# A change to a kernel

A Trainium2 kernel in raw Bass. Each change is traced through the code before it is run; then its result is given, and at the end why.

## The inputs

The reference program's inputs, by name, type and shape:

~~~text
x: float32 [1, 1024, 128]
ctx_1024: float32 [1, 6404, 128]
mask_BxSxS2_bk1: bool [1, 1024, 6404]
L0_xattn_Wq: float32 [128, 128]
L0_xattn_bq: float32 [128]
L0_xattn_Wk: float32 [128, 128]
L0_xattn_bk: float32 [128]
L0_xattn_Wv: float32 [128, 128]
L0_xattn_bv: float32 [128]
L0_xattn_Wo: float32 [128, 128]
L0_xattn_bo: float32 [128]
L0_ffn_gate_w: float32 [8, 128]
L0_ffn_w1: float32 [512, 8, 128]
L0_ffn_b1: float32 [8, 512]
L0_ffn_w2: float32 [128, 8, 512]
L0_ffn_b2: float32 [8, 128]
~~~

## The kernel

This version passes the check below. Parts that the changes do not touch are left out, as marked.

~~~python
import concourse.bass as bass
from concourse import mybir
from contextlib import ExitStack
F32 = mybir.dt.float32
BF16 = mybir.dt.bfloat16
U8 = mybir.dt.uint8
U16 = mybir.dt.uint16
I32 = mybir.dt.int32
U32 = mybir.dt.uint32
ACT = mybir.ActivationFunctionType
ALU = mybir.AluOpType
AX = mybir.AxisListType
P = 128
S, D, H = 1024, 128, 16
HD = D // H
S2 = 6404
E, F = 8, 512
QT = S // P
FT = F // P
T = -(-S2 // P)
PAD = T * P - S2
KW = T * P
SCALE = float(HD) ** -0.5
# ... lines 24 to 28 left out
XE = E + 1
# ... lines 30 to 32 left out
XS_CUTS = [(0, 2), (2, 8), (8, 16), (16, NT)]
WST = 1032
COMBOS = [(0, 0), (1, 0), (2, 0), (0, 1), (1, 1), (0, 2), (1, 2)]
# ... lines 36 to 38 left out
G = H // 2
CHUNKS = -(-T // 4)
BF16_ONES = 1.0 + 0x3F80 / 2.0 ** 23
BOUND = 40.0
CTX_CUTS = [(1, 12), (12, 24), (24, 36), (36, T)]
def build(nc, x, ctx_in, mask, Wq, bq, Wk, bk, Wv, bv, Wo, bo, gate_w, w1, b1, w2, b2, out):
    with ExitStack() as es:
# ... lines 46 to 54 left out
        ctx_sb = sb("ctx_sb", [P, T, D], F32)
# ... lines 56 to 62 left out
        bk_turned = sb("bk_turned", [1, D], F32)
        gateT = sb("gateT", [P, XE], F32)
        gx = sb("gx", [P, QT, XE], F32)
        b1T = sb("b1T", [P, E, FT], F32)
        b2_sb = sb("b2_sb", [E, D], F32)
        w1T = sb("w1T", [P, E, FT, P], F32)
        w2T = sb("w2T", [P, E, FT, D], F32)
        brow = sb("brow", [1, 4, D], F32)
        ones = sb("ones", [P, 512], F32)
        ident = sb("ident", [P, P], F32)
        identb = sb("identb", [P, P], BF16)
        nbig = sb("nbig", [P, P], BF16)
        maskT = sb("maskT", [P, 2, S], BF16)
        stat = sb("stat", [P, 5, QT], F32)
        keys = sb("keys", [P, G, P], BF16)
        keys_in = sb("keys_in", [P, G, P], BF16)
# ... lines 79 to 83 left out
        bq_turned = sb("bq_turned", [1, D], F32)
        qk_col = sb("qk_col", [P, 3], F32)
        gate_mid = sb("gate_mid", [E, 1], F32)
        bv_all = sb("bv_all", [P, D], F32)
        norms = sb("norms", [H, 4], F32)
        bound = sb("bound", [1, 5], F32)
# ... lines 90 to 92 left out
        shift_rows = sb("shift_rows", [P, 1], F32)
        shift_col = sb("shift_col", [P, 1], F32)
        hot = sb("hot", [64, 64], F32)
        plan = sb("plan", [1, 72], I32)
# ... lines 97 to 106 left out
        qres = arenaA[:, 1024:2048]
        qparts = arenaA[:, 2048:3584].bitcast(BF16).rearrange("p (c q) -> p c q", c=3)
        ctxT = ctx_sb[:, :, :].rearrange("p t k -> p (t k)")
        early = w2T[:, :, :, :].rearrange("p e a d -> p (e a d)")
        xT = early[:, 0:1024]
# ... lines 112 to 118 left out
        bo_all = ext[:, D:2 * D]
# ... lines 120 to 124 left out
        cT = arenaC[:, 512:640]
# ... lines 126 to 128 left out
        csT = arenaC[:, 1472:1473]
        kparts = arenaC[:, 1152:1344].bitcast(BF16).rearrange("p (c k) -> p c k", c=3)
# ... lines 131 to 138 left out
        after = ctx_sb[:, :, :].rearrange("p t d -> p (t d)")
# ... lines 140 to 143 left out
        lgx = after[:, 1800:1800 + QT * XE].rearrange("p (t e) -> p t e", e=XE)
        soft = after[:, 1872:1872 + QT * XE].rearrange("p (t e) -> p t e", e=XE)
        ln = after[:, 1944:1944 + 6 * QT].rearrange("p (a t) -> p a t", a=6)
        squared = after[:, 2048:3072].rearrange("p (t d) -> p t d", d=D)
        ctxq = after[:, 3072:4096].rearrange("p (t d) -> p t d", d=D)
# ... lines 149 to 155 stand in the diff
        rowkey = arenaB[:, 1:4, :].rearrange("p a b -> p (a b)")
        pick = w1flat[:, 1632:3168].bitcast(BF16)
        squares = early[:, 2176:2688].bitcast(BF16).rearrange("p (b k) -> p b k", b=2)
# ... lines 159 to 183 left out
        bank = es.enter_context(nc.psum_tensor("bank", [P, 8, 512], F32))
        maskT_ps = bank[:, 7, :].bitcast(BF16)
        b6 = bank[:, 6, :]
        sizes = bank[:, 4:6, :].rearrange("p a (t h) -> p (a t) h", h=H)
# ... lines 188 to 195 left out
        ctx_in_s = [sem(f"ctx_in{k}") for k in range(len(CTX_CUTS))]
# ... lines 197 to 201 left out
        def _(sp):
# ... lines 203 to 209 left out
            def context(k):
                t0, t1 = CTX_CUTS[k]
# ... lines 212 to 246 left out
            partial = sp.value_load(plan[0:1, 66:67], min_val=0, max_val=T)
            general = sp.value_load(plan[0:1, 65:66], min_val=0, max_val=1)
# ... lines 249 to 277 left out
            sp.wait_ge(s["outs"], 16)
# ... lines 279 to 291 stand in the diff
            nc.gpsimd.tensor_copy(identb[:, :], ident[:, :]).then_inc(s["const"], 1)
            nc.gpsimd.memset(nbig[:, :], 0.0).then_inc(s["const"], 1)
            nc.gpsimd.memset(tri[:, :], 1.0).then_inc(s["const"], 1)
            pool.wait_ge(s["const"], 6)
            nc.gpsimd.affine_select(out=nbig[:, :], in_=nbig[:, :], compare_op=ALU.not_equal, fill=-BIG,
                                    base=0, pattern=[[-1, P]], channel_multiplier=1).then_inc(s["const"], 1)
            nc.gpsimd.affine_select(out=tri[:, :], in_=tri[:, :], compare_op=ALU.is_gt, fill=0.0,
                                    base=0, pattern=[[1, 64]], channel_multiplier=-1).then_inc(s["const"], 1)
            nc.gpsimd.iota(iota_s[:, :], [[1, 64]], base=0, channel_multiplier=0,
                           allow_small_or_imprecise_dtypes=True).then_inc(s["const"], 1)
            nc.gpsimd.iota(iota_p[:, :], [[0, 1]], base=0, channel_multiplier=1,
# ... lines 303 to 312 stand in the diff
            for j, (part, _) in enumerate(COMBOS):
                nc.gpsimd.iota(sources[:, part, :, :, 8 + HD * j:8 + HD * (j + 1)], [[2, G], [1, 2], [H, HD]], base=0, channel_multiplier=0,
                               allow_small_or_imprecise_dtypes=True).then_inc(s["rowkey"], 1)
            nc.gpsimd.memset(shift_rows[:, :], 0.0).then_inc(s["rowkey"], 1)
            pool.wait_ge(s["rowkey"], len(COMBOS) + 2)
            for w in range(2):
                nc.gpsimd.memset(shift_rows[64 * w:64 * w + 1, :], 1.0).then_inc(s["rowkey"], 1)
            nc.gpsimd.memset(ones_rows, BF16_ONES).then_inc(s["ones_in"], 1)
            pool.wait_ge(s["ones_in"], 1)
            for w in range(2):
                pool.dma_start(qS[64 * w:64 * w + 8, :, :].bitcast(F32),
                               ones_rows.rearrange("p (a q) -> p a q", a=1).broadcast_to([8, G, 512])).then_inc(s["qzero"], 16)
            for w in range(2):
                nc.gpsimd.memset(keys_in[64 * w:64 * w + 8, :, :].bitcast(F32), 0.0).then_inc(s["kzero"], 1)
                pool.wait_ge(s["kzero"], w + 1)
# ... lines 328 to 337 stand in the diff
                tile = pool.value_load(place, min_val=0, max_val=T - 1)
                pool.wait_ge(projected, before)
                nc.gpsimd.tensor_copy(cT[:, :], ctx_sb[:, bass.ds(tile, 1), :].rearrange("p a d -> p (a d)")).then_inc(cb, 1)
# ... lines 341 to 344 left out
            general = pool.value_load(plan[0:1, 65:66], min_val=0, max_val=1)
# ... lines 346 to 357 left out
            nc.gpsimd.iota(fill[:, :, ROW - 1].bitcast(I32), [[P, 3]], base=PAIRS, channel_multiplier=1).then_inc(s["fill"], 1)
# ... lines 359 to 369 stand in the diff
            pool.wait_ge(s["u_ps"], 2)
# ... lines 371 to 396 left out
            for j in range(NT):
                pool.wait_ge(s["yacc"], j + 2)
                nc.gpsimd.indirect_dma_start(ys_dram, bass.IndirectOffsetOnAxis(ap=xs_sb[:, j, ROW - 1:ROW].bitcast(U32), axis=0),
                                             ysb[:, j % 3, :], None).then_inc(y_out[j % 3], 16)
        def layer_norm(dve, xin, xout, scratch, done, sqrt_done):
            c = [0]
            def step(ins):
                c[0] += 1
# ... lines 405 to 413 stand in the diff
            dve.wait_ge(sqrt_done, 1)
# ... lines 415 to 423 stand in the diff
            nc.vector.tensor_tensor(res[0], src, dst[0], ALU.subtract).then_inc(chain, 1)
# ... lines 425 to 427 left out
            nc.vector.tensor_tensor(dst[2], res[0], dst[1], ALU.subtract).then_inc(chain, 1)
        @block.vector
        def _(dve):
# ... lines 431 to 435 left out
            at = {"and": 0, "or": 0}
            def ors(b, t0, t1):
                c0, c1 = MASK_CUTS[b]
                words = slice(c0 * P // 4, c1 * P // 4)
                for t in range(t0, t1):
                    dve.wait_ge(mask_in[b][t], 16)
                    if t > 1:
                        dve.wait_ge(s["and_"], at["and"])
                    nc.vector.scalar_tensor_tensor(and_acc[:, words], maskw[:, 0, words] if t == 1 else and_acc[:, words], 1, maskw[:, t, words],
                                                   ALU.logical_shift_left, ALU.bitwise_or).then_inc(s["and_"], 1)
                    at["and"] += 1
            def folds(b):
# ... lines 448 to 458 left out
                while w > 1:
# ... lines 460 to 465 left out
                    at["or"] += 1
                dve.wait_ge(s["and_"], at["and"])
                dve.wait_ge(s["or_"], at["or"])
                ab = and_acc[:, :].bitcast(U8).rearrange("p (t b) -> p t b", b=P)[:, c0:c1, 0:4]
                ob = or_acc.bitcast(U8).rearrange("p (t b) -> p t b", b=P)[:, c0:c1, 0:4]
                nc.vector.tensor_reduce(cnt4[:, 0, c0:c1], ab, axis=AX.X, op=ALU.add)
# ... lines 472 to 528 stand in the diff
                nc.vector.tensor_scalar(kparts[:, 0, :], kt, qk_col[:, 1:2], None, ALU.add).then_inc(kch, 1)
                dve.wait_ge(kch, i * 4 + 1)
                nc.vector.scalar_tensor_tensor(kres[:, 0, :], kt, qk_col[:, 1:2], kparts[:, 0, :], ALU.add, ALU.subtract).then_inc(kch, 1)
                dve.wait_ge(kch, i * 4 + 2)
                nc.vector.tensor_copy(kparts[:, 1, :], kres[:, 0, :]).then_inc(kch, 1)
                dve.wait_ge(kch, i * 4 + 3)
                nc.vector.tensor_tensor(kparts[:, 2, :], kres[:, 0, :], kparts[:, 1, :], ALU.subtract).then_inc(kch, 1)
            def key_copy(i, read, copied):
                dve.wait_ge(read, i * 16 * KEY_DMAS + 16 * KEY_DMAS)
                nc.vector.tensor_copy(keys[:, :, :].bitcast(F32), keys_in[:, :, :].bitcast(F32)).then_inc(copied, 1)
            def parts(i):
# ... lines 540 to 554 stand in the diff
                dve.sem_inc(s["m_red"], 2)
# ... lines 556 to 558 left out
                dve.wait_ge(s["bias"], 3)
                key_copy(0, s["m_kr"], s["m_kc"])
                with dve.Fori(0, n) as i:
                    for u in range(16):
# ... lines 563 to 566 left out
                        nc.vector.tensor_reduce(tmax[:, :, 4 * hh:4 * hh + 4, t], bank[:, 2 * hh:2 * hh + 2, :].rearrange("p w (g k) -> p w g k", k=P),
                                                axis=AX.X, op=ALU.max).then_inc(s["m_red"], 1)
# ... lines 569 to 598 left out
                nc.vector.tensor_copy(maskT[:, bass.ds(i % 2, 1), :], maskT_ps.rearrange("p (a q) -> p a q", a=1)).then_inc(s["mc"], 1)
# ... lines 600 to 611 left out
            nc.vector.tensor_copy(vsrow[:, :], bank[0:1, 7, 256:384]).then_inc(s["cs_sb"], 1)
            dve.wait_ge(s["cs_ps"], 2)
            nc.vector.tensor_copy(vsumB[:, :], bank[:, 7, 384:512]).then_inc(s["cs_sb"], 1)
# ... lines 615 to 631 left out
            partial = dve.value_load(plan[0:1, 66:67], min_val=0, max_val=T)
# ... lines 633 to 640 left out
            for hf in range(2):
# ... lines 642 to 644 left out
                flag, weight, inv, tmp = (after[:, 5120 + 64 * k:5120 + 64 * k + (512 if k == 3 else 64)] for k in range(4))
# ... lines 646 to 668 left out
            def step(ins):
                c[0] += 1
                ins.then_inc(s["gt"], 1)
                dve.wait_ge(s["gt"], c[0])
# ... lines 673 to 782 left out
            for k in range(2):
                dve.wait_ge(s["acc0" if k == 0 else "acc1"], 16)
                if k == 1:
                    dve.wait_ge(s["fin"], 1)
# ... lines 787 to 792 stand in the diff
            nc.scalar.activation(gate_c, gate_raw, ACT.Identity, bias=gate_mid[:, :]).then_inc(s["gmid"], 1)
            act.wait_ge(s["row_in"], 64)
            for row, flat in ((0, bq_turned), (1, bk_turned)):
                nc.scalar.activation(flat[:, :].rearrange("p (d h) -> p h d", h=H), brow[0:1, row, :].rearrange("p (h d) -> p h d", d=HD), ACT.Copy).then_inc(s["qk_rows"], 1)
            act.wait_ge(s["wt_ps"], 1)
            nc.scalar.activation(wT[:, 0:4, :], bank[:, 4, :].rearrange("p (a b) -> p a b", a=4), ACT.Copy).then_inc(s["wt_sb"], 1)
# ... lines 799 to 823 stand in the diff
                    w = min(512, KW - 512 * c)
                    act.wait_ge(s["cc_ps"], c + 1)
                    nc.scalar.activation(ctxT[:, 512 * c:512 * c + w], bank[:, c % 2, 0:w], ACT.Copy, accum_out=csums[:, c:c + 1]).then_inc(s["cc_sb"], 1)
                if c >= 1:
                    w = min(512, KW - 512 * (c - 1))
                    act.wait_ge(s["kk_ps"], c)
# ... lines 830 to 850 stand in the diff
                    act.wait_ge(s["qk"], i * 16 + u + 18)
                    act.wait_ge(s["pv"], i * 8 + u // 2 + 1)
                    nc.scalar.activation(probs[u % 8], bank[:, 2 * (u % 2):2 * (u % 2) + 2, :].rearrange("p a b -> p (a b)"),
                                         ACT.Exp, scale=SCALE).then_inc(s["ex"], 1)
            nc.scalar.preload_act_table(ACT.Sqrt)
            for hf in range(2):
# ... lines 857 to 877 left out
            for j in range(NT):
# ... lines 879 to 881 left out
                for a in range(FT):
                    last = nc.scalar.activation(hT[:, j % 2, a, :], bank[:, 2 + j % 2, a * P:(a + 1) * P],
                                                ACT.Gelu_apprx_tanh, bias=wst[:, j % 3, 1024 + a:1025 + a])
                last.then_inc(s["hact"], 1)
# ... lines 886 to 892 stand in the diff
            last.then_inc(s["wt_ps"], 1)
            pe.wait_ge(s["gmid"], 2)
            pe.wait_ge(s["b1_in"], 16)
            last = nc.tensor.transpose(bank[:, 5, 0:E], gate_c, ident[0:E, 0:E])
            for a in range(FT):
# ... lines 898 to 909 stand in the diff
                        last.then_inc(s["xnT_ps"], 1)
            def queries():
                pe.wait_ge(s["wk_sb"], 2)
                pe.wait_ge(s["xT_sb"], 2)
                for k in range(2):
                    last = mm(bank[:, 2 + k, :], wq_turned[:, :], xT[:, 512 * k:512 * k + 512], start=True, stop=True)
                last.then_inc(s["q_ps"], 1)
            def query_norms():
                pe.wait_ge(s["hs"], 1)
                pe.wait_ge(s["qsqr"], 2)
                for k in range(2):
# ... lines 921 to 946 stand in the diff
                        pe.wait_ge(s["sqr"], c - 2)
                    mm(bank[:, 6 + (c - 1) % 2, 0:w], wk_turned[:, :], ctxT[:, 512 * (c - 1):512 * (c - 1) + w], start=True, stop=True).then_inc(s["kk_ps"], 1)
                if c >= 2:
                    w = min(512, KW - 512 * (c - 2))
                    pe.wait_ge(s["sqr"], c - 1)
# ... lines 952 to 987 stand in the diff
                    last = nc.tensor.transpose(maskT_ps[:, t * P:(t + 1) * P], mbf[:, t, :], identb[:, :])
                last.then_inc(s["mt"], 1)
            def project_keys(i, cb):
                pe.wait_ge(cb, i + 1)
                return mm(b6[:, P:2 * P], wk_turned[:, :], cT[:, :], start=True, stop=True)
            def project_values():
                return mm(b6[:, 2 * P:3 * P], cT[:, :], wT[:, 2, :], start=True, stop=True)
            def project(i, cb, kv, values):
                last = project_keys(i, cb)
                if values:
                    last = project_values()
# ... lines 999 to 1007 stand in the diff
                pe.wait_ge(s["qr"], 64)
# ... lines 1009 to 1036 left out
                pe.wait_ge(s["kones"], 1)
                pe.sem_inc(s["pe_at"], 1)
# ... lines 1039 to 1055 stand in the diff
                if k == 0:
                    pe.wait_ge(s["vc"], i + 1)
                for j in range(4):
                    q = 512 * (j % 2)
                    last = mm(bank[32 * j:32 * j + 32, 4 + k % 2, :], vcur[:, 4 * (k // 2) + j, :],
                              probs[(2 * k + j // 2) % 8][:, q:q + 512], start=True, stop=True, tile_position=(0, 32 * j))
# ... lines 1062 to 1078 stand in the diff
            project(1, s["cb"], s["kv"], True)
            pe.wait_ge(s["cs_sb"], 2)
            pe.wait_ge(s["s2"], 1)
            mm(bank[:, 7, 384:512], ones[0:1, 0:P], vsrow[0:1, :], start=True, stop=False)
            mm(bank[:, 7, 384:512], s2row[0:1, :], brow[0:1, 2, :], start=False, stop=True).then_inc(s["cs_ps"], 1)
# ... lines 1084 to 1090 stand in the diff
                    if k == 3:
                        pe.wait_ge(s["vn"], i + 2)
                        project_keys(i + 2, s["cb"])
                    if k == 5:
                        project_values().then_inc(s["kv"], 1)
                    scores(i, (2 * k + 3) % 16, 2 * k + 3, i + (k == 7), hides)
# ... lines 1097 to 1103 stand in the diff
            with pe.If(n - partial):
                with pe.Fori(partial, n) as i:
                    tile_steps(i, False)
            def sums_turn(half):
                for t in range(4 * half, 4 * half + 4):
                    for gg in range(4):
# ... lines 1110 to 1158 left out
            first = {j0: k for k, (j0, _) in enumerate(XS_CUTS)}
# ... lines 1160 to 1207 left out
~~~

## The check

Each version is built for the chip and then run in the instruction-level simulator with its race detector on. The run must end, and the outputs must be finite and agree with the reference within bounds. A version can fail by a data race, a semaphore race, a deadlock, NaN or inf, wrong values, a read of memory that it has not written, or a refusal by the build. The simulator fills memory that was never written with NaN and refuses most reads of bytes that still belong to an earlier tile.

## Change 1, to the kernel above

~~~diff
--- before.py
+++ after.py
@@ -149,7 +149,7 @@
         ctxqT = after[:, 4096:5120]
         g = after[:, 5120:5888].rearrange("p (a b) -> p a b", a=12)
         epi_e = after[0:E, 3072:4096]
-        nmax = early[:, 2688:2720].rearrange("p (a h) -> p a h", a=2)
+        nmax = early[:, 2736:2784].rearrange("p (a h) -> p a h", a=3)
         csums = early[:, 2720:2720 + CHUNKS]
         q_squares = arenaA[:, 3584:4096].bitcast(BF16).rearrange("p (b k) -> p b k", b=2)
         ones_rows = arenaB[0:8, 0, 0:512]
@@ -279,13 +279,14 @@
         @block.gpsimd
         def _(pool):
             pool.dma_start(gate_raw[:, :], gate_w).then_inc(s["gate_in"], 16)
+            nc.gpsimd.memset(ident[:, :], 0.0).then_inc(s["const"], 1)
+            nc.gpsimd.memset(ctx_sb[:, 0, :], 0.0).then_inc(s["ctxpad"], 1)
             pool.dma_start(b1_raw[:, :], b1).then_inc(s["b1_in"], 16)
-            pool.dma_start(b2_sb[:, :], b2).then_inc(s["b2_in"], 16)
-            pool.dma_start(bo_all, bo.rearrange("(a n) -> a n", a=1).broadcast_to([P, D])).then_inc(s["b2_in"], 16)
-            nc.gpsimd.memset(ident[:, :], 0.0).then_inc(s["const"], 1)
             pool.wait_ge(s["const"], 1)
             nc.gpsimd.affine_select(out=ident[:, :], in_=ident[:, :], compare_op=ALU.not_equal, fill=1.0,
                                     base=0, pattern=[[-1, P]], channel_multiplier=1).then_inc(s["const"], 1)
+            pool.wait_ge(s["ctxpad"], 1)
+            pool.dma_start(ctx_sb[PAD:P, 0, :], ctx_in[0, 0:P - PAD, :]).then_inc(s["ctx_in"], 16)
             nc.gpsimd.memset(ones[:, :], 1.0).then_inc(s["const"], 1)
             nc.gpsimd.memset(gateT[:, E:XE], -1.0 / D).then_inc(s["gxr"], 1)
             pool.wait_ge(s["const"], 3)
@@ -303,10 +304,10 @@
                            allow_small_or_imprecise_dtypes=True).then_inc(s["const"], 1)
             nc.gpsimd.iota(iota_e[:, :], [[0, QT], [1, E]], base=0, channel_multiplier=0,
                            allow_small_or_imprecise_dtypes=True).then_inc(s["const"], 1)
+            pool.dma_start(b2_sb[:, :], b2).then_inc(s["b2_in"], 16)
+            pool.dma_start(bo_all, bo.rearrange("(a n) -> a n", a=1).broadcast_to([P, D])).then_inc(s["b2_in"], 16)
             nc.gpsimd.memset(mask_u8[:, :, 0:PAD], 1).then_inc(s["pad"], 1)
-            nc.gpsimd.memset(ctx_sb[:, 0, :], 0.0).then_inc(s["ctxpad"], 1)
-            pool.wait_ge(s["ctxpad"], 1)
-            pool.dma_start(ctx_sb[PAD:P, 0, :], ctx_in[0, 0:P - PAD, :]).then_inc(s["ctx_in"], 16)
+            pool.wait_ge(s["ln"], 5)
             nc.gpsimd.memset(rowkey, -1.0).then_inc(s["rowkey"], 1)
             pool.wait_ge(s["rowkey"], 1)
             sources = rowkey.rearrange("p (c g w r) -> p c g w r", c=3, g=G, w=2)
@@ -328,10 +329,11 @@
             nc.gpsimd.memset(vcur[:, :, :], 0.0).then_inc(s["vzero"], 1)
             pool.wait_ge(s["vzero"], 1)
             nc.gpsimd.memset(vcur[:, :, HD:HD + 1], 1.0).then_inc(s["vinit"], 1)
-            pool.wait_ge(s["cc_sb"], CHUNKS)
+            pool.wait_ge(s["q_sb"], 2)
+            nc.gpsimd.tensor_copy(qparts[:, 1, :], qres).then_inc(s["q_sb"], 1)
+            pool.wait_ge(s["q_sb"], 3)
+            nc.gpsimd.tensor_tensor(qparts[:, 2, :], qres, qparts[:, 1, :], ALU.subtract).then_inc(s["q_sb"], 1)
             pool.wait_ge(s["plan_ready"], 1)
-            first = pool.value_load(plan[0:1, 0:1], min_val=0, max_val=T - 1)
-            nc.gpsimd.tensor_copy(cT[:, :], ctx_sb[:, bass.ds(first, 1), :].rearrange("p a d -> p (a d)")).then_inc(s["cb"], 1)
             nc.gpsimd.memset(s2row[:, :], float(S2)).then_inc(s["s2"], 1)
             n = pool.value_load(plan[0:1, 64:65], min_val=1, max_val=T)
             def tile_in(place, cb, projected, before):
@@ -359,11 +361,11 @@
             with pool.Fori(1, n + 2) as i:
                 tile_in(plan[0:1, bass.ds(i, 1)], s["cb"], s["kv"], i)
             pool.wait_ge(s["qk_sb"], 2)
-            pool.wait_ge(s["ln"], 12)
+            pool.wait_ge(s["ln"], 11)
             pool.wait_ge(s["b2_in"], 32)
             nc.gpsimd.tensor_tensor(gx[:, :, 0:E], x_gate.rearrange("p (t e) -> p t e", e=E),
                                     stat[:, 4, :].rearrange("p (t a) -> p t a", a=1).broadcast_to([P, QT, E]), ALU.mult).then_inc(s["gxr"], 1)
-            nc.gpsimd.tensor_scalar(gx[:, :, E:XE], stat[:, 0, :].rearrange("p (t a) -> p t a", a=1), -1.0, None, ALU.mult).then_inc(s["gxr"], 1)
+            nc.gpsimd.tensor_scalar(gx[:, :, E:XE], stat[:, 0, :].rearrange("p (t a) -> p t a", a=1), -1.0 / D, None, ALU.mult).then_inc(s["gxr"], 1)
             pool.wait_ge(s["gxr"], 3)
             nc.gpsimd.tensor_tensor(gx[:, :, :], gx[:, :, :], bo_x.rearrange("p (a e) -> p a e", a=1).broadcast_to([P, QT, XE]), ALU.add).then_inc(s["gxr"], 1)
             nc.gpsimd.tensor_tensor(x_sb[:, :, :], x_sb[:, :, :], bo_all.rearrange("p (a d) -> p a d", a=1).broadcast_to([P, QT, D]), ALU.add).then_inc(s["gxr"], 1)
@@ -405,9 +407,9 @@
                 ins.then_inc(done, 1)
                 dve.wait_ge(done, c[0])
             mean, var, root, inv, t1 = (stat[:, k, :] for k in range(5))
+            col = lambda a: a.rearrange("p (t a) -> p t a", a=1).broadcast_to([P, QT, D])
             step(nc.vector.tensor_reduce(mean, xin, axis=AX.X, op=ALU.add))
-            step(nc.vector.tensor_scalar(mean, mean, 1.0 / D, None, ALU.mult))
-            step(nc.vector.tensor_tensor(xout, xin, mean.rearrange("p (t a) -> p t a", a=1).broadcast_to([P, QT, D]), ALU.subtract))
+            step(nc.vector.scalar_tensor_tensor(xout, col(mean), -1.0 / D, xin, ALU.mult, ALU.add))
             step(nc.vector.tensor_tensor(scratch, xout, xout, ALU.mult))
             step(nc.vector.tensor_reduce(var, scratch, axis=AX.X, op=ALU.add))
             step(nc.vector.tensor_scalar(var, var, 1.0 / D, EPS, ALU.mult, ALU.add))
@@ -415,9 +417,9 @@
             step(nc.vector.reciprocal(inv, root))
             step(nc.vector.tensor_tensor(t1, var, inv, ALU.mult))
             step(nc.vector.tensor_tensor(t1, t1, root, ALU.add))
-            step(nc.vector.tensor_scalar(t1, t1, 0.5, None, ALU.mult))
             step(nc.vector.reciprocal(inv, t1))
-            nc.vector.tensor_tensor(xout, xout, inv.rearrange("p (t a) -> p t a", a=1).broadcast_to([P, QT, D]), ALU.mult).then_inc(done, 1)
+            nc.vector.scalar_tensor_tensor(xout, xout, 2.0, col(inv), ALU.mult, ALU.mult).then_inc(done, 1)
+            nc.vector.tensor_scalar(t1, t1, 0.5, None, ALU.mult).then_inc(done, 1)
         def parts3(dve, dst, src, res, chain, base):
             nc.vector.tensor_copy(dst[0], src).then_inc(chain, 1)
             dve.wait_ge(chain, base + 1)
@@ -472,57 +474,67 @@
                 last = nc.vector.tensor_reduce(cnt4[:, 1, c0:c1], ob, axis=AX.X, op=ALU.add)
                 if b == len(MASK_CUTS) - 1:
                     last.then_inc(s["pl_sb"], 1)
+            dve.wait_ge(s["pad"], 1)
+            ors(0, 1, 2)
             dve.wait_ge(s["rowkey"], len(COMBOS) + 4)
             nc.vector.tensor_scalar(pick, rowkey, iota_p[:, :], None, ALU.is_equal).then_inc(s["pick"], 1)
+            ors(0, 2, 4)
             dve.wait_ge(s["qk_sb"], 1)
             dve.wait_ge(s["q_sb"], 1)
             nc.vector.scalar_tensor_tensor(qres, qp, qk_col[:, 0:1], qparts[:, 0, :], ALU.add, ALU.subtract).then_inc(s["q_sb"], 1)
-            dve.wait_ge(s["pad"], 1)
-            ors(0, 1, QT)
-            dve.wait_ge(s["q_sb"], 3)
-            nc.vector.tensor_tensor(qparts[:, 2, :], qres, qparts[:, 1, :], ALU.subtract).then_inc(s["q_sb"], 1)
+            ors(0, 4, QT)
             folds(0)
-            ors(1, 1, QT)
+            dve.wait_ge(s["kn_ps"], 8)
+            nc.vector.tensor_reduce(nmax[:, 1, :], sizes[:, 0:32, :].rearrange("p t h -> p h t"), axis=AX.X, op=ALU.max).then_inc(s["bd"], 1)
+            ors(1, 1, QT - 1)
+            dve.wait_ge(s["kb_ps"], 1)
+            nc.vector.tensor_copy(bv_all[:, :], bank[:, 3, P:2 * P]).then_inc(s["kb_sb"], 1)
             dve.wait_ge(s["kn_ps"], CHUNKS)
             nc.vector.tensor_reduce(nmax[:, 0, :], sizes[:, T:T + QT, :].rearrange("p t h -> p h t"), axis=AX.X, op=ALU.max).then_inc(s["bd"], 1)
-            nc.vector.tensor_reduce(nmax[:, 1, :], sizes[:, 0:T, :].rearrange("p t h -> p h t"), axis=AX.X, op=ALU.max).then_inc(s["bd"], 1)
+            nc.vector.tensor_reduce(nmax[:, 2, :], sizes[:, 32:T, :].rearrange("p t h -> p h t"), axis=AX.X, op=ALU.max).then_inc(s["bd"], 1)
+            ors(1, QT - 1, QT)
+            dve.wait_ge(s["bd_ps"], 1)
+            nc.vector.tensor_reduce(norms[:, 0:1], bank[0:H, 2, 0:P], axis=AX.X, op=ALU.max).then_inc(s["bd"], 1)
+            nc.vector.tensor_reduce(norms[:, 1:2], bank[0:H, 2, P:3 * P], axis=AX.X, op=ALU.max).then_inc(s["bd"], 1)
+            dve.wait_ge(s["bd"], 5)
+            nc.vector.tensor_tensor(norms[:, 2:3], norms[:, 0:1], norms[:, 1:2], ALU.mult).then_inc(s["bd"], 1)
             folds(1)
-            dve.wait_ge(s["kb_ps"], 1)
-            nc.vector.tensor_copy(bv_all[:, :], bank[:, 3, P:2 * P]).then_inc(s["kb_sb"], 1)
+            dve.wait_ge(s["bd_ps"], 2)
+            nc.vector.tensor_reduce(bound[:, 0:1], bank[0:1, 4, 0:H], axis=AX.X, op=ALU.max).then_inc(s["bd"], 1)
             dve.wait_ge(s["pl_ps"], 1)
             nc.vector.tensor_scalar(tcol[0:T, 0:1], b6[0:T, 0:1], 255.0 * 4 * P - 0.5, None, ALU.is_lt)
             nc.vector.tensor_scalar(tcol[0:T, 1:2], b6[0:T, 1:2], 0.5, None, ALU.is_lt).then_inc(s["pl_sb"], 1)
             dve.wait_ge(s["pl_sb"], 2)
             nc.vector.tensor_tensor(tcol[0:T, 2:3], tcol[0:T, 0:1], tcol[0:T, 1:2], ALU.subtract).then_inc(s["pl_sb"], 1)
-            nc.vector.tensor_reduce(csT[:, :], csums, axis=AX.X, op=ALU.add).then_inc(s["cs_sb"], 1)
-            dve.wait_ge(s["bd_ps"], 1)
-            nc.vector.tensor_reduce(norms[:, 0:2], bank[0:H, 2, 0:2 * P].rearrange("p (a k) -> p a k", a=2), axis=AX.X, op=ALU.max).then_inc(s["bd"], 1)
-            dve.wait_ge(s["bd"], 3)
-            nc.vector.tensor_tensor(norms[:, 2:3], norms[:, 0:1], norms[:, 1:2], ALU.mult).then_inc(s["bd"], 1)
+            dve.wait_ge(s["bd_sqrt"], 1)
+            nc.vector.tensor_scalar(bound[:, 2:3], bound[:, 1:2], BOUND / SCALE, None, ALU.is_le).then_inc(s["bd"], 1)
+            dve.wait_ge(s["bd"], 8)
+            nc.vector.tensor_scalar(plan[0:1, 65:66], bound[:, 2:3], -1.0, 1.0, ALU.mult, ALU.add).then_inc(s["bd"], 1)
+            nc.vector.scalar_tensor_tensor(bound[:, 3:4], bound[:, 1:2], -1.0, bound[:, 2:3], ALU.mult, ALU.mult).then_inc(s["bd"], 1)
             dve.wait_ge(s["pl_ps"], 2)
             nc.vector.tensor_tensor(tcol[0:T, 3:4], b6[0:T, 4:5], tcol[0:T, 1:2], ALU.mult).then_inc(s["pl_sb"], 1)
             dve.wait_ge(s["pl_sb"], 4)
             nc.vector.scalar_tensor_tensor(tcol[0:T, 4:5], b6[0:T, 3:4], tcol[0:T, 2:3], tcol[0:T, 3:4], ALU.mult, ALU.add).then_inc(s["pl_sb"], 1)
             dve.wait_ge(s["pl_sb"], 5)
             nc.vector.tensor_scalar(hot[0:T, :], iota_s[0:T, :], tcol[0:T, 4:5], tcol[0:T, 0:1], ALU.is_equal, ALU.mult).then_inc(s["pl_sb"], 1)
-            dve.wait_ge(s["bd_ps"], 2)
-            nc.vector.tensor_reduce(bound[:, 0:1], bank[0:1, 4, 0:H], axis=AX.X, op=ALU.max).then_inc(s["bd"], 1)
+            dve.wait_ge(s["bd_row"], 1)
+            dve.wait_ge(s["rowkey"], len(COMBOS) + 4)
+            nc.vector.tensor_tensor(shift_col[:, :], bank[:, 4, 64:65], shift_rows[:, :], ALU.mult).then_inc(s["bias"], 1)
+            dve.wait_ge(s["bd"], 10)
             dve.wait_ge(s["pl_ps"], 3)
             nc.vector.tensor_copy(plan[0:1, 0:64], b6[0:1, 64:128])
             nc.vector.tensor_scalar(bound[:, 4:5], b6[0:1, 128:129], 0.5, None, ALU.is_lt).then_inc(s["pl_sb"], 1)
+            nc.vector.tensor_scalar(plan[0:1, 64:65], b6[0:1, 128:129], 1.0, None, ALU.max)
             dve.wait_ge(s["pl_sb"], 7)
-            nc.vector.tensor_tensor(plan[0:1, 66:67], b6[0:1, 129:130], bound[:, 4:5], ALU.add)
-            nc.vector.tensor_scalar(plan[0:1, 64:65], b6[0:1, 128:129], 1.0, None, ALU.max).then_inc(s["pl_sb"], 1)
-            dve.wait_ge(s["bd_sqrt"], 1)
-            nc.vector.tensor_scalar(bound[:, 2:3], bound[:, 1:2], BOUND / SCALE, None, ALU.is_le).then_inc(s["bd"], 1)
-            dve.wait_ge(s["bd"], 6)
-            nc.vector.tensor_scalar(plan[0:1, 65:66], bound[:, 2:3], -1.0, 1.0, ALU.mult, ALU.add).then_inc(s["bd"], 1)
-            nc.vector.scalar_tensor_tensor(bound[:, 3:4], bound[:, 1:2], -1.0, bound[:, 2:3], ALU.mult, ALU.mult).then_inc(s["plan_ready"], 1)
+            nc.vector.tensor_tensor(plan[0:1, 66:67], b6[0:1, 129:130], bound[:, 4:5], ALU.add).then_inc(s["plan_ready"], 1)
             dve.wait_ge(s["plan_ready"], 1)
-            dve.wait_ge(s["kb_sb"], 1)
             tile0 = dve.value_load(plan[0:1, 0:1], min_val=0, max_val=T - 1)
+            dve.wait_ge(s["cc_sb"], CHUNKS)
+            nc.vector.tensor_copy(cT[:, :], ctx_sb[:, bass.ds(tile0, 1), :].rearrange("p a d -> p (a d)")).then_inc(s["cb"], 1)
             nc.vector.tensor_copy(mbf[:, :, :], mask_u8[:, :, bass.ds(tile0 * P, P)]).then_inc(s["mb"], 1)
             n = dve.value_load(plan[0:1, 64:65], min_val=1, max_val=T)
+            general = dve.value_load(plan[0:1, 65:66], min_val=0, max_val=1)
+            dve.wait_ge(s["kb_sb"], 1)
             def key_parts(i, kv, projected, kch):
                 dve.wait_ge(kv, projected)
                 kt = b6[:, P:2 * P]
@@ -540,15 +552,13 @@
                 key_parts(i, s["kv"], i + 1, s["kch"])
                 nc.vector.tensor_tensor(vnext[:, :], b6[:, 2 * P:3 * P], bv_all[:, :], ALU.add).then_inc(s["vn"], 1)
             dve.sem_inc(s["kc"], 1)
-            dve.wait_ge(s["bd_row"], 1)
-            dve.wait_ge(s["rowkey"], len(COMBOS) + 4)
-            nc.vector.tensor_tensor(shift_col[:, :], bank[:, 4, 64:65], shift_rows[:, :], ALU.mult).then_inc(s["bias"], 1)
             parts(0)
             dve.wait_ge(s["mt"], 2)
             nc.vector.tensor_copy(maskT[:, 0, :], maskT_ps).then_inc(s["mc"], 1)
             dve.wait_ge(s["kzero"], 2)
-            nc.vector.tensor_copy(keys_in[0:1, :, :].rearrange("p g k -> p (g k)"), bank[0:1, 4, 64:65].broadcast_to([1, G * P])).then_inc(s["bias"], 1)
-            general = dve.value_load(plan[0:1, 65:66], min_val=0, max_val=1)
+            dve.wait_ge(s["bias"], 1)
+            nc.vector.tensor_copy(keys_in[0:1, :, :].rearrange("p g k -> p (g k)"), shift_col[0:1, :].broadcast_to([1, G * P])).then_inc(s["bias"], 1)
+            nc.vector.tensor_reduce(csT[:, :], csums, axis=AX.X, op=ALU.add).then_inc(s["cs_sb"], 1)
             with dve.If(general):
                 nc.vector.memset(rmax[:, :, :, :], -4.0 * BIG).then_inc(s["m_max"], 1)
                 dve.sem_inc(s["m_kc"], 1)
@@ -787,6 +797,7 @@
                 nc.vector.tensor_tensor(x2, x2, back[k].rearrange("p (t d) -> p t d", d=D), ALU.add).then_inc(s["fin"], 1)
         @block.scalar
         def _(act):
+            nc.scalar.preload_act_table(ACT.Sqrt)
             act.wait_ge(s["gate_in"], 16)
             nc.scalar.activation(gate_c, gate_raw, ACT.Copy, scale=-1.0 / D, accum_out=gate_mid[:, :]).then_inc(s["gmid"], 1)
             act.wait_ge(s["gmid"], 1)
@@ -799,25 +810,24 @@
             act.wait_ge(s["wt_sb"], 1)
             for which, turn in ((1, wk_turned), (0, wq_turned)):
                 nc.scalar.activation(turn[:, :].rearrange("p (d h) -> p h d", h=H), wT[:, which, :].rearrange("p (h d) -> p h d", d=HD), ACT.Copy).then_inc(s["wk_sb"], 1)
-            act.wait_ge(s["ln"], 6)
-            nc.scalar.activation(stat[:, 2, :], stat[:, 1, :], ACT.Sqrt).then_inc(s["sqrt"], 1)
+            act.wait_ge(s["qk_ps"], 1)
+            nc.scalar.activation(qk_col[:, :], bank[:, 6, 0:3], ACT.Copy).then_inc(s["qk_sb"], 1)
             act.wait_ge(s["wt_ps"], 2)
             nc.scalar.activation(gateT[:, 0:E], bank[:, 5, 0:E], ACT.Copy).then_inc(s["wt_sb"], 1)
+            act.wait_ge(s["ln"], 5)
+            nc.scalar.activation(stat[:, 2, :], stat[:, 1, :], ACT.Sqrt).then_inc(s["sqrt"], 1)
             nc.scalar.activation(b1T[:, :, :].rearrange("p e a -> p a e"), bank[:, 5, 64:64 + FT * E].rearrange("p (a e) -> p a e", a=FT), ACT.Copy).then_inc(s["wt_sb"], 1)
-            act.wait_ge(s["qk_ps"], 1)
-            nc.scalar.activation(qk_col[:, :], bank[:, 5, 128:131], ACT.Copy).then_inc(s["qk_sb"], 1)
             act.wait_ge(s["qk_sb"], 1)
-            act.wait_ge(s["const"], 11)
+            act.wait_ge(s["const"], 3)
             nc.scalar.activation(bo_cols, ones[:, 0:P], ACT.Copy, scale=qk_col[:, 2:3]).then_inc(s["gmid"], 1)
             for k in range(2):
                 act.wait_ge(s["xnT_ps"], k + 1)
                 nc.scalar.activation(xT[:, 512 * k:512 * k + 512], bank[:, 2 + k, :], ACT.Copy).then_inc(s["xT_sb"], 1)
-            act.wait_ge(s["q_ps"], 1)
-            nc.scalar.activation(qparts[:, 0, :], bank[:, 2:4, :].rearrange("p a b -> p (a b)"), ACT.Identity, bias=qk_col[:, 0:1]).then_inc(s["q_sb"], 1)
             for c in range(CHUNKS + 1):
-                if c == 3:
-                    act.wait_ge(s["q_sb"], 2)
-                    nc.scalar.activation(qparts[:, 1, :], qres, ACT.Copy).then_inc(s["q_sb"], 1)
+                if c == 1:
+                    act.wait_ge(s["q_ps"], 1)
+                    nc.scalar.activation(qparts[:, 0, :], bank[:, 2:4, :].rearrange("p a b -> p (a b)"), ACT.Identity, bias=qk_col[:, 0:1]).then_inc(s["q_sb"], 1)
+                if c == 4:
                     for k in range(2):
                         nc.scalar.activation(q_squares[:, k, :], bank[:, 2 + k, :], ACT.Square, bias=qk_col[:, 0:1]).then_inc(s["qsqr"], 1)
                 if c < CHUNKS:
@@ -830,21 +840,22 @@
                     if c >= 3:
                         act.wait_ge(s["kn_ps"], c - 2)
                     nc.scalar.activation(squares[:, (c - 1) % 2, 0:w], bank[:, 6 + (c - 1) % 2, 0:w], ACT.Square, bias=qk_col[:, 1:2]).then_inc(s["sqr"], 1)
+            act.wait_ge(s["bd"], 7)
+            nc.scalar.activation(bound[:, 1:2], bound[:, 0:1], ACT.Sqrt, scale=1.02).then_inc(s["bd_sqrt"], 1)
+            nc.scalar.preload_act_table(ACT.Exp)
             act.wait_ge(s["qk_ps"], 2)
             nc.scalar.activation(ext[:, 0:P], bank[:, 7, 0:P], ACT.Copy).then_inc(s["qk_sb"], 1)
-            act.wait_ge(s["bd"], 5)
-            nc.scalar.activation(bound[:, 1:2], bound[:, 0:1], ACT.Sqrt, scale=1.02).then_inc(s["bd_sqrt"], 1)
-            act.wait_ge(s["plan_ready"], 1)
-            n = act.value_load(plan[0:1, 64:65], min_val=1, max_val=T)
-            nc.scalar.preload_act_table(ACT.Exp)
-            act.wait_ge(s["bias"], 1)
-            act.wait_ge(s["kzero"], 2)
-            nc.scalar.activation(keys_in[64:65, :, :].rearrange("p g k -> p (g k)"), bank[64:65, 4, 64:65].broadcast_to([1, G * P]), ACT.Copy).then_inc(s["bias"], 1)
             act.wait_ge(s["qw"], 16 * len(Q_RUNS))
             act.wait_ge(s["qn_ps"], 1)
             nc.scalar.activation(arenaA[:, :].rearrange("p (a b) -> p a b", b=512), ones[:, :].rearrange("p (a b) -> p a b", a=1).broadcast_to([P, 8, 512]), ACT.Copy, scale=0.0).then_inc(s["ac"], 1)
-            act.wait_ge(s["k0_ps"], 1)
-            nc.scalar.activation(keys[:, :, :].rearrange("p g k -> p (g k)"), bank[:, 0:2, :].rearrange("p a b -> p (a b)"), ACT.Identity, bias=shift_col[:, :]).then_inc(s["kc"], 1)
+            act.wait_ge(s["plan_ready"], 1)
+            n = act.value_load(plan[0:1, 64:65], min_val=1, max_val=T)
+            act.wait_ge(s["bias"], 1)
+            act.wait_ge(s["kzero"], 2)
+            nc.scalar.activation(keys_in[64:65, :, :].rearrange("p g k -> p (g k)"), shift_col[64:65, :].broadcast_to([1, G * P]), ACT.Copy).then_inc(s["bias"], 1)
+            for hf in range(2):
+                act.wait_ge(s["k0_ps"], hf + 1)
+                nc.scalar.activation(keys[:, 4 * hf:4 * hf + 4, :].rearrange("p g k -> p (g k)"), bank[:, 4 + hf, :], ACT.Identity, bias=shift_col[:, :]).then_inc(s["kc"], 1)
             act.sem_inc(s["ex"], 2)
             with act.Fori(0, n) as i:
                 for u in range(16):
@@ -886,7 +897,7 @@
         @block.tensor
         def _(pe):
             mm = nc.tensor.matmul
-            pe.wait_ge(s["const"], 11)
+            pe.wait_ge(s["const"], 2)
             pe.wait_ge(s["w_in"], 64)
             for i in range(4):
                 last = nc.tensor.transpose(bank[:, 4, i * P:(i + 1) * P], wraw[:, i, :], ident[:, :])
@@ -898,12 +909,12 @@
                 last = nc.tensor.transpose(bank[:, 5, 64 + a * E:64 + (a + 1) * E], b1_raw[:, a * P:(a + 1) * P], ident[0:E, 0:E])
             last.then_inc(s["wt_ps"], 1)
             pe.wait_ge(s["qk_rows"], 2)
-            pe.wait_ge(s["wt_sb"], 3)
-            mm(bank[:, 5, 130:131], brow[0:1, 3, :], ones[0:1, 0:1], start=True, stop=True)
-            mm(bank[:, 5, 128:129], bq_turned[:, :], ones[0:1, 0:1], start=True, stop=True)
-            mm(bank[:, 5, 129:130], bk_turned[:, :], ones[0:1, 0:1], start=True, stop=True).then_inc(s["qk_ps"], 1)
+            pe.wait_ge(s["const"], 3)
+            mm(b6[:, 2:3], brow[0:1, 3, :], ones[0:1, 0:1], start=True, stop=True)
+            mm(b6[:, 0:1], bq_turned[:, :], ones[0:1, 0:1], start=True, stop=True)
+            mm(b6[:, 1:2], bk_turned[:, :], ones[0:1, 0:1], start=True, stop=True).then_inc(s["qk_ps"], 1)
             def normed_turn():
-                pe.wait_ge(s["ln"], 12)
+                pe.wait_ge(s["ln"], 10)
                 for t in range(QT):
                     last = nc.tensor.transpose(bank[:, 2 + t // 4, (t % 4) * P:(t % 4 + 1) * P], xn[:, t, :], ident[:, :])
                     if t % 4 == 3:
@@ -921,26 +932,27 @@
                     for t in range(4):
                         last = mm(sizes[:, T + 4 * k + t, :], q_squares[:, k, t * P:(t + 1) * P], headsel[:, :], start=True, stop=True)
                 last.then_inc(s["qn_ps"], 1)
+            cuts = {t0: k for k, (t0, _) in enumerate(CTX_CUTS)}
+            def context_turn(c):
+                if c >= 2:
+                    pe.wait_ge(s["cc_sb"], c - 1)
+                for t in range(4 * c, min(4 * c + 4, T)):
+                    if t in cuts:
+                        pe.wait_ge(ctx_in_s[cuts[t]], 16)
+                    last = nc.tensor.transpose(bank[:, c % 2, (t - 4 * c) * P:(t - 4 * c + 1) * P], ctx_sb[:, t, :], ident[:, :])
+                last.then_inc(s["cc_ps"], 1)
             normed_turn()
+            pe.wait_ge(s["ctx_in"], 16)
+            context_turn(0)
             queries()
-            pe.wait_ge(s["ctx_in"], 16)
             pe.wait_ge(s["qk_sb"], 1)
-            pe.wait_ge(s["wk_sb"], 2)
             pe.wait_ge(s["hs"], 1)
-            cuts = {t0: k for k, (t0, _) in enumerate(CTX_CUTS)}
-            for c in range(CHUNKS + 2):
-                if c == 5:
+            for c in range(1, CHUNKS + 2):
+                if c == 7:
                     query_norms()
                 if c < CHUNKS:
-                    tiles = range(4 * c, min(4 * c + 4, T))
-                    if c >= 2:
-                        pe.wait_ge(s["cc_sb"], c - 1)
-                    for t in tiles:
-                        if t in cuts:
-                            pe.wait_ge(ctx_in_s[cuts[t]], 16)
-                        last = nc.tensor.transpose(bank[:, c % 2, (t - 4 * c) * P:(t - 4 * c + 1) * P], ctx_sb[:, t, :], ident[:, :])
-                    last.then_inc(s["cc_ps"], 1)
-                if 1 <= c <= CHUNKS:
+                    context_turn(c)
+                if c <= CHUNKS:
                     w = min(512, KW - 512 * (c - 1))
                     pe.wait_ge(s["cc_sb"], c)
                     if c >= 3:
@@ -952,36 +964,39 @@
                     for t in range(w // P):
                         last = mm(sizes[:, 4 * (c - 2) + t, :], squares[:, (c - 2) % 2, t * P:(t + 1) * P], headsel[:, :], start=True, stop=True)
                     last.then_inc(s["kn_ps"], 1)
-            pe.wait_ge(s["sqr"], CHUNKS)
+            pe.wait_ge(s["q_sb"], 2)
+            mm(bank[:, 3, P:2 * P], ones[0:1, 0:P], brow[0:1, 2, :], start=True, stop=True).then_inc(s["kb_ps"], 1)
             pe.wait_ge(s["gmid"], 3)
             pe.wait_ge(s["gxr"], 1)
+            pe.wait_ge(s["wt_sb"], 3)
             mm(bank[:, 7, 0:XE], wraw[:, 3, :], gateT[:, :], start=True, stop=True)
             mm(bank[:, 7, XE:2 * XE], bo_cols, gateT[:, :], start=True, stop=True)
-            for t in range(QT):
-                last = mm(bank[:, 7, 2 * XE + t * E:2 * XE + (t + 1) * E], xT[:, t * P:(t + 1) * P], gateT[:, 0:E], start=True, stop=True)
+            pe.wait_ge(s["bd"], 3)
+            for a in range(3):
+                last = nc.tensor.transpose(bank[0:H, 2, a * P:(a + 1) * P], nmax[:, a, :], ident[:, :])
+            last.then_inc(s["bd_ps"], 1)
+            def own_logits(t):
+                return mm(bank[:, 7, 2 * XE + t * E:2 * XE + (t + 1) * E], xT[:, t * P:(t + 1) * P], gateT[:, 0:E], start=True, stop=True)
+            for t in range(4):
+                own_logits(t)
+            pe.wait_ge(s["bd"], 6)
+            mm(bank[0:1, 4, 0:H], norms[:, 2:3], ident[0:H, 0:H], start=True, stop=True).then_inc(s["bd_ps"], 1)
+            for t in range(4, QT):
+                last = own_logits(t)
             last.then_inc(s["qk_ps"], 1)
-            pe.wait_ge(s["q_sb"], 2)
-            mm(bank[:, 3, P:2 * P], ones[0:1, 0:P], brow[0:1, 2, :], start=True, stop=True).then_inc(s["kb_ps"], 1)
             pe.wait_ge(s["pl_sb"], 1)
             mm(b6[0:T, 0:1], cnt4[:, 0, :], ones[:, 0:1], start=True, stop=True)
             mm(b6[0:T, 1:2], cnt4[:, 1, :], ones[:, 0:1], start=True, stop=True).then_inc(s["pl_ps"], 1)
-            pe.wait_ge(s["bd"], 2)
-            nc.tensor.transpose(bank[0:H, 2, 0:P], nmax[:, 0, :], ident[:, :])
-            nc.tensor.transpose(bank[0:H, 2, P:2 * P], nmax[:, 1, :], ident[:, :]).then_inc(s["bd_ps"], 1)
             pe.wait_ge(s["pl_sb"], 3)
             mm(b6[0:T, 3:4], tri[0:T, 0:T], tcol[0:T, 2:3], start=True, stop=True)
             mm(b6[0:T, 4:5], tri[0:T, 0:T], tcol[0:T, 1:2], start=True, stop=False)
             mm(b6[0:T, 4:5], ones[0:T, 0:T], tcol[0:T, 2:3], start=False, stop=True).then_inc(s["pl_ps"], 1)
-            pe.wait_ge(s["bd"], 4)
-            mm(bank[0:1, 4, 0:H], norms[:, 2:3], ident[0:H, 0:H], start=True, stop=True).then_inc(s["bd_ps"], 1)
+            pe.wait_ge(s["bd"], 10)
+            mm(bank[:, 4, 64:65], ones[0:1, 0:P], bound[0:1, 3:4], start=True, stop=True).then_inc(s["bd_row"], 1)
             pe.wait_ge(s["pl_sb"], 6)
             mm(b6[0:1, 64:128], iota_p[0:T, :], hot[0:T, :], start=True, stop=True)
             mm(b6[0:1, 128:129], tcol[0:T, 0:1], ones[0:T, 0:1], start=True, stop=True)
             mm(b6[0:1, 129:130], tcol[0:T, 2:3], ones[0:T, 0:1], start=True, stop=True).then_inc(s["pl_ps"], 1)
-            pe.wait_ge(s["plan_ready"], 1)
-            mm(bank[:, 4, 64:65], ones[0:1, 0:P], bound[0:1, 3:4], start=True, stop=True).then_inc(s["bd_row"], 1)
-            pe.wait_ge(s["pl_sb"], 8)
-            n = pe.value_load(plan[0:1, 64:65], min_val=1, max_val=T)
             def mask_turn(i):
                 pe.wait_ge(s["mb"], i + 1)
                 for t in range(QT):
@@ -999,9 +1014,12 @@
                 last.then_inc(kv, 1)
             project(0, s["cb"], s["kv"], True)
             pe.sem_inc(s["mt"], 1)
+            pe.wait_ge(s["plan_ready"], 1)
+            n = pe.value_load(plan[0:1, 64:65], min_val=1, max_val=T)
+            general = pe.value_load(plan[0:1, 65:66], min_val=0, max_val=1)
+            partial = pe.value_load(plan[0:1, 66:67], min_val=0, max_val=T)
             pe.wait_ge(s["qk_sb"], 2)
             mask_turn(0)
-            general = pe.value_load(plan[0:1, 65:66], min_val=0, max_val=1)
             with pe.If(general):
                 pe.wait_ge(s["mc"], 1)
                 pe.wait_ge(s["vn"], 1)
@@ -1039,17 +1057,23 @@
             pe.sem_inc(s["pv"], 4)
             pe.sem_inc(s["qk"], 16)
             pe.sem_inc(s["qk"], 1)
-            def scores(i, u, ui, tile, hides):
-                pe.wait_ge(s["ex"], i * 16 + ui + 1)
+            def hide(u, tile):
+                kk = u // 2
+                cols = slice(512 * (kk % 2), 512 * (kk % 2) + 512)
+                for a in range(2):
+                    mm(bank[:, 2 * (u % 2) + a, :], nbig[:, :], maskT[:, bass.ds(tile % 2, 1), cols].rearrange("p a q -> p (a q)"), start=True, stop=False)
+            def products(u, hides):
                 kk = u // 2
                 g, cols = 2 * (kk // 2) + u % 2, slice(512 * (kk % 2), 512 * (kk % 2) + 512)
-                if hides:
-                    for a in range(2):
-                        mm(bank[:, 2 * (u % 2) + a, :], nbig[:, :], maskT[:, bass.ds(tile % 2, 1), cols].rearrange("p a q -> p (a q)"), start=True, stop=False)
                 for a in range(2):
                     rows = slice(64 * a, 64 * a + 64)
                     last = mm(bank[:, 2 * (u % 2) + a, :], keys[rows, g, :], qS[rows, g, cols], start=not hides, stop=True, tile_position=(64 * a, 0))
                 last.then_inc(s["qk"], 1)
+            def scores(i, u, ui, tile, hides):
+                pe.wait_ge(s["ex"], i * 16 + ui + 1)
+                if hides:
+                    hide(u, tile)
+                products(u, hides)
             def values(i, k):
                 pe.wait_ge(s["ex"], i * 16 + 2 * k + 4)
                 pe.wait_ge(s["ac"], i * 8 + k + 1)
@@ -1062,17 +1086,22 @@
                 last.then_inc(s["pv"], 1)
             pe.wait_ge(s["kch"], 4)
             pe.wait_ge(s["pick"], 1)
+            pe.wait_ge(s["bias"], 3)
             for gg in range(G):
                 for part in range(3):
                     at = (part * G + gg) * P
-                    last = mm(bank[:, gg // 4, gg % 4 * P:(gg % 4 + 1) * P], pick[:, at:at + P], kparts[:, part, :], start=(part == 0), stop=(part == 2))
-            last.then_inc(s["k0_ps"], 1)
+                    last = mm(bank[:, 4 + gg // 4, gg % 4 * P:(gg % 4 + 1) * P], pick[:, at:at + P], kparts[:, part, :], start=(part == 0), stop=(part == 2))
+                if gg % 4 == 3:
+                    last.then_inc(s["k0_ps"], 1)
+            pe.wait_ge(s["mc"], 1)
+            hide(0, 0)
+            hide(1, 0)
             pe.wait_ge(s["qr"], 64)
             pe.wait_ge(s["qzero"], 32)
             pe.wait_ge(s["kc"], 2)
-            pe.wait_ge(s["mc"], 1)
-            scores(0, 0, 0, 0, True)
-            scores(0, 1, 1, 0, True)
+            products(0, True)
+            products(1, True)
+            pe.wait_ge(s["kc"], 3)
             pe.wait_ge(s["cs_sb"], 1)
             mm(bank[0:1, 7, 256:384], csT[:, :], wT[:, 2, :], start=True, stop=True).then_inc(s["cs_ps"], 1)
             pe.wait_ge(s["vn"], 1)
@@ -1084,7 +1113,7 @@
             def tile_steps(i, hides):
                 for k in range(8):
                     if k == 7:
-                        pe.wait_ge(s["kc"], i + 3)
+                        pe.wait_ge(s["kc"], i + 4)
                         if hides:
                             pe.wait_ge(s["mc"], i + 2)
                     scores(i, (2 * k + 2) % 16, 2 * k + 2, i + (k == 7), hides)
@@ -1097,7 +1126,6 @@
                     values(i, k)
                     if k == 3 and hides:
                         mask_turn(i + 1)
-            partial = pe.value_load(plan[0:1, 66:67], min_val=0, max_val=T)
             with pe.If(partial):
                 with pe.Fori(0, partial) as i:
                     tile_steps(i, True)
~~~

### Trace

1. Hunks in diff order.
 - `nmax` moves to `early[:, 2736:2784]` with three planes.
 - Pool preamble: the `ctx_sb` tile 0 memset and DMA come earlier, the b2/bo DMAs later, and a `ln` 5 wait is added before `rowkey`.
 - Pool takes over `qparts` 1 and 2 (`q_sb`) and loses the first `cT` copy (`cb`).
 - The `gx` scale becomes -1/D with `ln` 11.
 - `layer_norm` shrinks to 11 increments.
 - DVE: `ors`, `nmax`, `norms`, `bound` and plan are reordered (`bd`, `pl_sb`, `plan_ready`), and it gains the `cT` copy.
 - DVE: `keys_in[0:1]` now reads `shift_col`, and `csT` comes later.
 - ACT: Sqrt preload; `qk_col` from bank 6; `q_squares` at c == 4; the table and `bias` work is reordered; the `keys` copy is split in two from banks 4 and 5 (`kc`).
 - PE: smaller `const` waits, `context_turn`, three transposes in bank 2, `bd_row` earlier, k0 into banks 4 and 5, and `hide`/`products` split with `kc` counts raised.

2. Sizes: T = 51, PAD = 124, CHUNKS = 13. `csums` is 2720..2732, `squares` ends at 2688, and `nmax` is 48 columns at 2736..2783. These printed views of `early` are disjoint. Other views of `early` are left out.

3. Layer norm. The steps are: sum 1, centre 2, square 3, sum 4, var 5. ACT waits `ln` 5 for the sqrt. Then reciprocal 6, product 7, add 8, reciprocal 9, `xout` 10, half 11. The centring computes `mean * (-1/D) + xin` with `mean` now a sum, which is right. `inv` is 1/t1 and the last step multiplies by 2, equal to 1/(t1/2). PE waits 10 and Pool waits 11. `gx` column E takes -sum/D, the former -mean. Values agree.

4. Does the `ln` 5 wait in Pool close a cycle? `ln` needs x and DVE only, and DVE's `rowkey` wait follows its `pad` wait. `pad` is incremented by Pool before the `ln` wait. No cycle appears.

5. `const`. PE now waits 2, later 3: ident memset 1, affine 2, ones 3. It later reads `tri`, `iota_p`, `nbig` and `identb`. `tri` is read after `pl_sb` 3, which comes after DVE's wait on `rowkey` 11. Those `rowkey` increments sit after every constant in Pool's queue, which the Trainium skill's PSUM page calls strict FIFO. The GPSIMD page warns that Pool's own cores may run ahead between instructions, but an instruction's increment waits for all eight cores, so a later instruction's increment implies that each core finished the earlier one. `mask_turn` and `hide` come after `plan_ready`. Closed.

6. `qk_col`. Three one-column matmuls write bank 6; ACT reads it and gives `qk_sb` 1. PE waits `qk_sb` 1 before the first kk matmul in bank 6. The bank 5 transposes no longer have a wait behind them, but PE's next bank 5 write is `query_norms` at c == 7. That waits `qsqr` 2, from ACT work behind the `b1T` copy. `gateT` is used after `wt_sb` 3. Closed.

7. Context loop. `context_turn(0)` gives `cc_ps` 1, then `queries` gives `q_ps` 1. ACT c=0 uses `cc_ps` 1 and c=1 uses `q_ps` 1. At c=7 PE needs `qsqr` 2, which ACT issues at c=4 before `cc_ps` 5. ACT at c=4 needs only earlier PE work. At c=14 PE waits `sqr` 13, so the deleted `sqr` wait was redundant. No hang.

8. `q_squares` once stood behind `act.wait_ge(s["q_sb"], 2)`; now nothing orders it against DVE's `qres`. Both read banks 2 and 3, all partitions. Data is unaffected: both are reads, and `q_squares` (3584:4096) is disjoint from `qres` and `qparts`. PE's next write to bank 3 waits `q_sb` 2 and follows `qsqr` 2. The Trainium skill's PSUM page says two readers on one bank and quadrant in the same cycle still collide. On silicon that is a hazard; whether the detector counts two reads is not shown. This stays open as a possible B.

9. `bd`. `kn_ps` 8 covers tiles 0..31, exactly bank 4 (32 × 16 = 512 columns), and later PE writes go to bank 5. Increments: nmax 1, 2, 3; norms 4, 5; product 6; bound 7; compare 8; plan65 9; bound3 10. PE waits 3, 6 and 10; ACT waits 7. `norms[:, 1]` reads `P:3 * P`, both key planes. Correct.

10. `pl_sb`. folds 1, tcol 2, 3, then 4, 5, hot 6, bound4 7. PE waits 1, 3, 6. Before `pl_sb` 3, DVE has passed `bd_ps` 2, which PE issues ahead of its `pl_sb` 1 wait. `bd_row` needs `bd` 10, all DVE work not waiting on PE's later part. plan64 is issued before plan66, whose increment is `plan_ready`; DVE is strict FIFO. plan65 is behind `bd` 10. No cycle.

11. `cb`. DVE waits `cc_sb` 13, writes `cT` and increments to 1. Pool's next `cT` copy waits `kv`, first 1, which PE gives after `cb` 1. Increments of the two engines are ordered. `project(0)` writes `b6` after DVE's last plan read. Closed.

12. `q_sb`. ACT 1, DVE 2, Pool 3 and 4, each behind the previous. Pool's inputs and outputs are SBUF. The output DMA's wait is left out; the total is still 4.

13. Bias. `shift_col` gives 1; DVE and ACT both wait 1 and write partitions 0 and 64 of `keys_in`, where `shift_rows` is 1.0, so values match. PE waits `bias` 3 before k0 overwrites bank 4. ACT's `bias` now sits behind `qw`, which needs `q_sb` 4 and not k0; the SP lines that issue it are left out.

14. k0 and `kc`. Groups 0..3 go to bank 4 with `k0_ps` 1, groups 4..7 to bank 5 with 2. ACT reads bank 4 while PE writes bank 5. `kc`: DVE's `sem_inc` 1 precedes `kch` 4 in DVE order, and ACT adds 2 and 3. `products(0)` and `products(1)` use g = 0 and 1, held in the first half. PE waits 3 before any `values` writes banks 4 and 5, and `i + 4` replaces `i + 3`. `hide` uses start=True in banks 0..3; outside the general branch their earlier readers lie behind `cb` 1, and `products` accumulates with start=False. The `ex` waits that vanished were met by `sem_inc(ex, 2)`. The general branch's last waits are left out.

15. `csT` reads `csums` later, after DVE's own `cc_sb` 13 wait, and PE waits `cs_sb` 1. The writes that reuse `early` for `w2T` are in left-out lines and cannot be judged.

16. Weighing: counts, values and banks close in the printed lines. The riskiest new access to memory is the k0 write into bank 4, closed by `pe.wait_ge(s["bias"], 3)`. The remaining doubts are the unordered pair of reads in step 8 and the later `csums` read. The forecast is a pass, with a bank conflict or race as the leading alternative.

Verdict before the run: it passes the check (chance of passing: 66 in 100).

### Result

The version failed with a data race.

~~~text
PsumBankConflict: PSUM bank conflict (core 0): Activation READ(bank) and the earlier DVE READ(bank) both use PSUM bank 2, partitions 0-31, and nothing orders them: the earlier instruction is DVE instruction #17 and engine Activation is only synchronized with DVE instructions through #12.
Prior Instruction I-622 : DVE TensorScalarPtr wait:S[q_sb]>=1 out=[dt.float32@arenaA_set+1024:[[4096, 128], [1, 1024]]] in=[dt.float32@bank_set+1024:[[4096, 128], [1, 1024]], dt.float32@qk_col_set:[[3, 128], [1, 1]], dt.bfloat16@arenaA_set+4096:[[8192, 128], [1, 1024]]] op0=AluOpType.add reverse0=False op1=AluOpType.subtract reverse1=False apply_transpose=False is_tensor_scalar_addr=False is_scalar_tensor_tensor=True is_tensor_tensor_scan=False negate_second_output=False  update:S[q_sb]++1
Current Instruction I-2120 : ACT Activation out=[dt.bfloat16@arenaA_set+7168:[[8192, 128], [1, 512]]] in=[dt.float32@bank_set+1024:[[4096, 128], [1, 512]], dt.float32@qk_col_set:[[3, 128], [1, 1]], 1, 0] func=ActivationFunctionType.Square  update:S[qsqr]++1
~~~

## Trying a fix

Step 8 found this fault. I-622 is DVE's `qres` read of banks 2 and 3, and I-2120 is ACT's first `q_squares` read, in bank 2. The change dropped ACT's `q_sb` 2 wait with the moved copy; restoring the wait alone leaves `qparts` 1 on Pool.

~~~diff
--- before.py
+++ after.py
@@ -829,4 +829,5 @@
                     nc.scalar.activation(qparts[:, 0, :], bank[:, 2:4, :].rearrange("p a b -> p (a b)"), ACT.Identity, bias=qk_col[:, 0:1]).then_inc(s["q_sb"], 1)
                 if c == 4:
+                    act.wait_ge(s["q_sb"], 2)
                     for k in range(2):
                         nc.scalar.activation(q_squares[:, k, :], bank[:, 2 + k, :], ACT.Square, bias=qk_col[:, 0:1]).then_inc(s["qsqr"], 1)
~~~

The second `q_sb` increment comes from the DVE read itself, so both ACT squares follow it. DVE's path there needs `q_sb` 1 from c == 1 and Pool's `rowkey`, nothing printed from ACT at c == 4 or later. Pool's increments 3 and 4 follow its own wait for 2, so the new wait brings no race. No count changes. A later fault, or a reuse of `early` in left-out lines, remains possible. Chance of passing: 77 in 100.

The patched version passed the check.

The pass confirms that the restored wait removes the conflict on both banks; the patched version was not run on a chip. The wait cures the fault and keeps the rest of the change, including Pool's `qparts` copies. It gives up the overlap of the squares, and of ACT's work queued behind them, with a `qres` read that is late.

## Why change 1 failed

The deciding rule is in the message, which counts two reads by different engines on one bank and quadrant, and in the Trainium skill's PSUM page, which includes reads against reads. Before the change the wait for `q_sb` 2 protected both squares. A chip is exposed too: by that page, reads that overlap in time raise `PSUM_COLLISION` and mostly return wrong data. Whether these two overlap on a chip was not measured.

The trace in hindsight. Step 8 found the exact pair and then left it open: "whether the detector counts two reads is not shown". The skill page cited in that step counts two readers, and no ordering edge stood between them. That was enough to forecast a failure, yet step 16 demoted it to "remaining doubts" and forecast a pass. Its claim that "counts, values and banks close in the printed lines" was false for banks 2 and 3.

Step 8 also says "Data is unaffected", since both are reads. On a chip that contradicts the page: colliding readers mostly get wrong data.

The second doubt, the later `csums` read, was not reported, and the patched version passes with that read left as it is.

To carry over. When a wait is removed or moved beside a PSUM read or write, list every other engine that reads or writes the same bank and quadrant, and require an order through semaphores between each pair, two reads included. An unordered pair found this way decides the forecast.
